# A change to a kernel

A Trainium2 kernel in raw Bass. Each change is traced through the code before it is run; then its result is given, and at the end why.

## The inputs

From the reference program:

~~~python
kernel_name = 'mk_xattn_ffn_d4_seqx_r8_d59ff1'
~~~

The reference program's inputs, by name, type and shape:

~~~text
x: float32 [4, 256, 128]
ctx_1024: float32 [4, 64, 128]
fside_SxS2_0: float32 [256, 64]
mask_BxS_bf1: bool [4, 256]
L0_xattn_Wq: float32 [128, 128]
L0_xattn_Wk: float32 [128, 128]
L0_xattn_Wv: float32 [128, 128]
L0_xattn_Wo: float32 [128, 128]
L0_ffn_Wr: float32 [128, 8]
L0_ffn_W1: float32 [8, 128, 512]
L0_ffn_W2: float32 [8, 512, 128]
L1_xattn_fm_w: float32 [8, 8]
L1_xattn_fm_b: float32 [8]
L1_xattn_fc_w: float32 [128, 256]
L1_xattn_fc_b: float32 [128]
L1_ffn_gate_w: float32 [16, 128]
L1_ffn_Wg: float32 [16, 512, 128]
L1_ffn_Wu: float32 [16, 512, 128]
L1_ffn_Wd: float32 [16, 128, 512]
L1_ffn_Sg: float32 [256, 128]
L1_ffn_Su: float32 [256, 128]
L1_ffn_Sd: float32 [128, 256]
L2_xattn_W_q: float32 [128, 128]
L2_xattn_W_k: float32 [128, 128]
L2_xattn_W_v: float32 [128, 128]
L2_xattn_W_o: float32 [128, 128]
L2_ffn_Wr: float32 [128, 16]
L2_ffn_Wg: float32 [16, 128, 64]
L2_ffn_Wu: float32 [16, 128, 64]
L2_ffn_Wd: float32 [16, 64, 128]
L2_ffn_Sg: float32 [128, 128]
L2_ffn_Su: float32 [128, 128]
L2_ffn_Sd: float32 [128, 128]
L3_xattn_Wq: float32 [16, 128, 64]
L3_xattn_Wk: float32 [16, 128, 64]
L3_xattn_Wv: float32 [16, 128, 64]
L3_xattn_Wo: float32 [1024, 128]
L3_ffn_router_w: float32 [8, 128]
L3_ffn_gate_w: float32 [8, 352, 128]
L3_ffn_up_w: float32 [8, 352, 128]
L3_ffn_down_w: float32 [8, 128, 352]
~~~

## The kernel

This version passes the check below. Parts that the changes do not touch are left out, as marked.

~~~python
import math
from contextlib import ExitStack
import concourse.bass as bass
from concourse import mybir
ALU = mybir.AluOpType
ACT = mybir.ActivationFunctionType
AX = mybir.AxisListType
F32 = mybir.dt.float32
# ... lines 9 to 14 stand in the diff
T = TOK // P
B = 4
KEYS = 64
BK = B * KEYS
H = 16
PAIRS = H // 2
# ... lines 21 to 24 left out
CLIP = 50.0
E = [8, 16, 16, 8]
CAP = [320, 128]
# ... lines 28 to 39 stand in the diff
          wr0, wr1, wr2, wr3, fw0, fw1, fw2, fw3, sh1, sh2, out):
    with ExitStack() as ctx:
        def sb(name, shape, dt=F32):
            return ctx.enter_context(nc.sbuf_tensor(name, shape, dt))
        sems = {}
        def S(name):
            if name not in sems:
                sems[name] = ctx.enter_context(nc.semaphore(name.replace(" ", "_")))
            return sems[name]
        bank = [ctx.enter_context(nc.psum_tensor(f"bank{i}", [P, 512], F32)) for i in range(8)]
# ... lines 50 to 57 left out
        ident = sb("ident", [P, P])
        hm8 = sb("hm8", [P, 16])
# ... lines 60 to 63 left out
        chan_i = sb("chan_i", [P, 1], I32)
# ... lines 65 to 81 left out
        w3 = wbig[:, 0:8 * F3_UNIT]
# ... lines 83 to 94 left out
        pr = sb("pr", [P, 2, H, KEYS])
# ... lines 96 to 99 left out
        on = sb("on", [P, 2, 256])
        onT = sb("onT", [P, 2, 256])
        hm4 = sb("hm4", [P, 4])
# ... lines 103 to 133 left out
        rq = sb("rq", [P, T * 16])
# ... lines 135 to 137 left out
        rm = sb("rm", [P, T])
# ... lines 139 to 154 stand in the diff
        sh1_sb = sb("sh1_sb", [P, 6, P])
# ... lines 156 to 158 left out
        eo = sb("eo", [P, 3, P])
# ... lines 160 to 180 stand in the diff
        own0 = sb("own0", [96, 4, 4, 16])
        tok_ab0 = sb("tok_ab0", [96, 2, 16])
        spread0 = sb("spread0", [96, 2, 8, 16])
        empty = sb("empty", [P, 20])
        to_row = sb("to_row", [P, 20], I32)
# ... lines 186 to 201 left out
        yd = nc.dram_tensor("choices0", (2 * TOK, D), F32, kind="Internal").ap()
# ... lines 203 to 205 left out
        slots = Vb[:, 0:BLOCKS * 2 * D].rearrange("p (b c) -> p b c", b=BLOCKS)
# ... lines 207 to 213 stand in the diff
        in_first = sb("in_first", [P, 8])
        to_more = sb("to_more", [P, 8])
        slot_hot = sb("slot_hot", [P, T, BLOCKS], BF16)
        more = sb("more", [P, BLOCKS * 8])
        in_block = kblk_bf[:, 0, 0:T * P].rearrange("p (t r) -> p t r", t=T)
# ... lines 219 to 224 left out
        ebf = sb("ebf", [P, BLOCKS])
        eoff = sb("eoff", [P, BLOCKS], I32)
# ... lines 227 to 252 left out
        def _(sp):
# ... lines 254 to 323 left out
            for e in range(5, 8):
                sp.dma_start(w3[:, e * F3_UNIT:(e + 1) * F3_UNIT], fw3[e]).then_inc(S("w3_in"), 16)
# ... lines 326 to 329 left out
            for e in range(5):
                sp.dma_start(w3[:, e * F3_UNIT:(e + 1) * F3_UNIT], fw3[e]).then_inc(S("w3_in"), 16)
            rowd3_t = rowd3.rearrange("(t p) c -> p t c", p=P)
            sp.wait_ge(S("attn_done"), 4)
# ... lines 334 to 339 stand in the diff
            step = [0]
            def chain(ins):
                ins.then_inc(S("pool_step"), 1)
                step[0] += 1
                pool.wait_ge(S("pool_step"), step[0])
            chain(pool.memset(neghalf[:, :], -0.5))
            chain(pool.memset(ident[:, :], 0.0))
            chain(pool.affine_select(out=ident[:, :], in_=ident[:, :], compare_op=ALU.not_equal, fill=1.0,
                                     base=0, pattern=[[-1, P]], channel_multiplier=1))
            chain(pool.memset(hm8[:, :], 1.0))
            chain(pool.affine_select(out=hm8[:, :], in_=hm8[:, :], compare_op=ALU.is_ge, fill=0.0,
                                     base=0, pattern=[[-8, 16]], channel_multiplier=1))
            pool.affine_select(out=hm8[:, :], in_=hm8[:, :], compare_op=ALU.is_ge, fill=0.0,
                               base=7, pattern=[[8, 16]], channel_multiplier=-1).then_inc(S("const"), 1)
            pool.wait_ge(S("const"), 1)
            def later_constants():
# ... lines 356 to 360 left out
                chain(pool.iota(odd64[:, :].rearrange("p (q r) -> p q r", r=2), pattern=[[0, 4], [64, 2]], base=0, channel_multiplier=0,
                                allow_small_or_imprecise_dtypes=True))
# ... lines 363 to 367 left out
                chain(pool.affine_select(out=tri_bf[:, :], in_=ones_bf[:, :], compare_op=ALU.is_ge, fill=0.0,
                                         base=0, pattern=[[1, P]], channel_multiplier=-1))
# ... lines 370 to 378 left out
                for m, nd in ((hm16, 16), (hm64, 64)):
                    nh = P // nd
                    chain(pool.memset(m[:, :], 1.0))
                    chain(pool.affine_select(out=m[:, :], in_=m[:, :], compare_op=ALU.is_ge, fill=0.0,
                                             base=0, pattern=[[-nd, nh]], channel_multiplier=1))
                    chain(pool.affine_select(out=m[:, :], in_=m[:, :], compare_op=ALU.is_ge, fill=0.0,
                                             base=nd - 1, pattern=[[nd, nh]], channel_multiplier=-1))
                chain(pool.iota(iota_row[:, :], pattern=[[1, P]], base=0, channel_multiplier=0,
                          allow_small_or_imprecise_dtypes=True))
                chain(pool.iota(iota_col[:, :], pattern=[[1, 1]], base=0, channel_multiplier=1,
                          allow_small_or_imprecise_dtypes=True))
# ... lines 390 to 396 stand in the diff
            def rsqrt_part(n, h):
# ... lines 398 to 514 left out
        def _(pe):
# ... lines 516 to 926 left out
            def experts0():
                def tokens(g):
                    pe.wait_ge(S("large"), g + 1)
# ... lines 930 to 937 stand in the diff
                    pe.matmul(bank[4 if g == 0 else 0][:, 0:10], spread0[:, g].rearrange("p a c -> p (a c)"), of_block[:, :],
# ... lines 939 to 943 left out
                def turn_in(p, blocks):
                    if p:
                        pe.wait_ge(S("x_Tc"), 2 * p)
# ... lines 947 to 952 left out
                def up(s):
                    e, m = divmod(s, 4)
                    if m == 0:
                        pe.wait_ge(S(f"w_in{e % 4}"), 16 * (e // 4 + 1))
                        pe.wait_ge(S("x_Tc"), e + 1)
                    if s >= 2:
                        pe.wait_ge(S("x_h"), s - 1)
                    cols = slice((e % 2) * CAP[0], (e % 2 + 1) * CAP[0])
                    pe.matmul(bank[s % 2][:, 0:CAP[0]], wring[:, e % 4, m * P:(m + 1) * P], xgT0[:, (e // 2) % 2, cols],
                              start=True, stop=True).then_inc(S("x_up"), 1)
                def down(s):
                    e, m = divmod(s, 4)
                    pe.wait_ge(S("x_h"), s + 1)
                    if m == 0 and e >= 2:
                        pe.wait_ge(S("yT0"), e - 1)
                    pe.matmul(bank[6 + e % 2][:, 0:CAP[0]], wring[:, e % 4, 512 + m * P:512 + (m + 1) * P], hh[:, s % 4, 0:CAP[0]],
                              start=(m == 0), stop=(m == 3)).then_inc(S("x_down"), 1)
# ... lines 970 to 996 left out
                def up(q, wg, wu, u):
                    r, cols = q % 2, slice((q % 2) * 512, (q % 2 + 1) * 512)
                    pe.wait_ge(S("h2"), q + (CREDIT - 1))
                    pe.matmul(bank[2 * r][:, :], wg, xnT[:, cols], start=True, stop=True)
                    if u is not None:
                        pe.matmul(bank[4 + r][:, :], pair_of[:, u, :, :].rearrange("p s m -> p (s m)"), gT3[:, cols],
                                  start=True, stop=True)
                    pe.matmul(bank[2 * r + 1][:, :], wu, xnT[:, cols], start=True, stop=True).then_inc(S("gu2"), 1)
                def down(q, wd):
                    pe.wait_ge(S("h2"), q + (CREDIT + 1))
                    pe.matmul(bank[6 + q % 2][:, :], wd, hh[:, q % 2, :], start=False, stop=False,
                              skip_group_check=True).then_inc(S("down2"), 1)
# ... lines 1009 to 1041 left out
            def experts3():
# ... lines 1043 to 1050 left out
                for t in range(T):
                    if t % 4 == 0:
                        pe.wait_ge(S("num_t"), 4 + t // 4 + 1)
# ... lines 1054 to 1063 stand in the diff
                    keep_busy(1, c)
                def turn_in(b):
                    k = b % 8
                    pe.wait_ge(S(f"gathered{k}"), 16 * (3 - k % 2) + (64 if k < 4 else 0) + 16 * (b // 8 + 1))
# ... lines 1068 to 1127 stand in the diff
                        turn_in(b + 2)
                    down(b)
            def shared1():
                def up(s, which):
                    m, n = s % 2, s // 2
                    if s >= 2:
                        pe.wait_ge(S("sg1") if which == 0 else S("h1"), s - 1)
                    mm = pe.matmul(bank[2 * m + which][:, :], sh1_sb[:, 2 * which + m, :], xnT[:, n * 512:(n + 1) * 512], start=True, stop=True)
                    if which == 1:
                        mm.then_inc(S("gu1"), 1)
                def down(t):
                    pe.wait_ge(S("h1"), 2 * (t // 4) + 2)
                    for m in range(2):
                        mm = pe.matmul(bank[6 + t // 4][:, (t % 4) * P:(t % 4 + 1) * P],
                                       hh[:, 2 * (t // 4) + m, (t % 4) * P:(t % 4 + 1) * P], sh1_sb[:, 4 + m, :],
                                       start=(m == 0), stop=(m == 1), skip_group_check=True)
                    if t % 4 == 3:
                        mm.then_inc(S("down1"), 1)
                return up, down
            def shared1_first():
                up, down = shared1()
# ... lines 1149 to 1151 left out
            def shared1_beside(i):
                up, down = shared1()
                for s, which in (((1, 0),), ((1, 1),), ((2, 0),), ((2, 1),), ((3, 0),), ((3, 1),), (), (), (), ())[i]:
                    up(s, which)
                for t in ((), (), (), (), (0,), (1,), (2, 3), (4, 5), (6, 7), ())[i]:
# ... lines 1157 to 1163 stand in the diff
                    pe.wait_ge(S("a_p"), g + 1)
                    for t in range(T):
                        pe.matmul(out, part(a_num[0], t, g), part(large[1], t, g), start=(t == 0), stop=False)
                    pe.wait_ge(S("num_t"), 2 + g + 1)
                    for t in range(1, T):
                        mm = pe.matmul(out, part(a_num[1], t, g), part(large[1], t, g), start=False, stop=(t == T - 1))
# ... lines 1170 to 1176 stand in the diff
                tokens(1)
                spread_rows(1)
                keep_busy(3, 0)
                def turn_in(e):
                    pe.wait_ge(S(f"gathered{e % 4}"), 16 * (3 - e % 2) + 16 * (e // 4 + 1))
                    pe.wait_ge(S("x_Tc"), 8 + e)
                    pe.transpose(bank[4][:, 0:P], xgr[:, e % XGR, 0:D], ident[:, :]).then_inc(S("x_T"), 1)
                def up_x(e):
                    pe.wait_ge(S(f"w_in{e % 4}"), 16 * (LOADS[1][e % 4] + e // 4 + 1))
# ... lines 1186 to 1239 left out
        def _(act):
            def copy(dst, src):
                return act.activation(dst, src, ACT.Copy)
# ... lines 1243 to 1406 left out
            def normed(layer):
                for c in range(2):
                    act.wait_ge(S("f_xT"), 2 * layer + c + 1)
                    copy(xnT[:, c * 512:(c + 1) * 512], bank[c][:, :]).then_inc(S("f_xTc"), 1)
# ... lines 1411 to 1416 left out
                act.activation(sg[0:k, s % 2, :], bank[2 * (s % 2)][0:k, :], func).then_inc(S(f"sg{layer}"), 1)
# ... lines 1418 to 1424 stand in the diff
                    if p >= 2:
                        act.wait_ge(S("x_up"), 8 * (p - 1))
                    n = (3 * P, 2 * P)[i]
                    copy(xgT0[:, p % 2, 3 * P * i:3 * P * i + n], bank[2 + i][:, 0:n]).then_inc(S("x_Tc"), 1)
                turned_in(0, 0)
                for s in range(32):
# ... lines 1431 to 1438 left out
                    act.activation(hh[:, s % 4, 0:CAP[0]], bank[s % 2][:, 0:CAP[0]], ACT.Relu).then_inc(S("x_h"), 1)
            def experts1():
# ... lines 1441 to 1446 left out
                for s in range(4):
# ... lines 1448 to 1454 stand in the diff
                    if e >= 2:
                        act.wait_ge(S("x_up"), 32 + e - 1)
                    copy(xgT[:, e % 2, :], bank[4][:, 0:P]).then_inc(S("x_Tc"), 1)
                def gelu(e):
                    act.wait_ge(S("x_gate"), e + 1)
                    if e >= 2:
                        act.wait_ge(S("x_h"), 32 + e - 1)
                    act.activation(sg[:, e % 2, :], bank[e % 2][:, :], ACT.Gelu).then_inc(S("x_sg"), 1)
# ... lines 1463 to 1473 left out
            def experts3():
                act.activation(table_try[:, :], neghalf[:, 0:1], ACT.Silu)
                act.wait_ge(S("slot_hot"), 1)
                act.activation(num3[:, :, 0, :], slot_hot[:, :, :], ACT.Copy, scale=tok_p1[:, 0:1]).then_inc(S("num_p"), 1)
                def turned_in(b):
                    act.wait_ge(S("x_T"), 24 + b + 1)
                    if b >= 2:
# ... lines 1481 to 1505 stand in the diff
                        turned_in(b + 2)
            def add_out(layer):
                for c in range(2):
                    act.wait_ge(S("f_sum"), c + 1)
                    copy(yT[:, c, :], bank[6 + c][:, :]).then_inc(S("f_yT"), 1)
# ... lines 1511 to 1531 left out
        def _(dve):
            step = [0]
            def chain(ins):
                ins.then_inc(S("dve_step"), 1)
                step[0] += 1
                dve.wait_ge(S("dve_step"), step[0])
# ... lines 1538 to 1557 left out
            def mask_keys0():
                dve.wait_ge(S("proj"), 1)
                dve.wait_ge(S("hm4"), 1)
                for half in range(2):
                    dve.tensor_tensor(
                        out=kb0[:, 2 * half:2 * half + 2, :, :],
                        in0=bank[0][:, half * P:(half + 1) * P].rearrange("p (b k) -> p b k", b=2).unsqueeze(2).broadcast_to([P, 2, 4, KEYS]),
                        in1=hm4[:, :].unsqueeze(1).unsqueeze(3).broadcast_to([P, 2, 4, KEYS]), op=ALU.mult).then_inc(S("kblk"), 1)
# ... lines 1566 to 1569 left out
                                    ).then_inc(S("kblk"), 1)
# ... lines 1571 to 1587 stand in the diff
                dve.tensor_copy(pair_block[:, :, 3:5], both[:, :, 4:6])
# ... lines 1589 to 1607 left out
            def values2():
                dve.wait_ge(S("vclear"), 2 + 1)
                dve.wait_ge(S("vproj"), 5 + 1)
                src = bank[1][:, :].rearrange("p (b j r s n) -> p b j r s n", b=B, j=4, r=2, s=2)
                for r in range(2):
                    for half in range(2):
                        rows, c0 = slice(64 * half, 64 * half + 64), 16 * r + 8 * half
# ... lines 1615 to 1824 left out
            def ev(t, layer):
                return t[:, 0:NP[layer]].rearrange("p (t e) -> p t e", t=T)
# ... lines 1827 to 1841 left out
            def route(layer):
# ... lines 1843 to 1879 left out
                split(ev(rq, 2), pres[:, :, :], [gparts[:, :, 16 * k:16 * k + 16] for k in range(3)])
                dve.sem_inc(S("gates"), 1)
                dve.wait_ge(S("gates_T"), 1)
                dve.tensor_copy(gT3[:, :], bank[4][0:48, :].bitcast(BF16)).then_inc(S("gT3"), 1)
# ... lines 1884 to 1898 stand in the diff
                        one_hots(large[0], hi, 24, g).then_inc(S("large"), 1)
                    else:
                        one_hots(small[1], hi, 8, g).then_inc(S("small"), 1)
                        one_hots(large[1], lo, 16, g).then_inc(S("large"), 1)
# ... lines 1903 to 1930 stand in the diff
                        cols, got = slice(10 * g, 10 * g + 10), bank[4 if g == 0 else 0][:, 0:10]
                        chain(dve.tensor_scalar(empty[:, cols], got, 0.0, float(1 << 20), ALU.is_equal, ALU.mult))
                        chain(dve.scalar_tensor_tensor(out=to_row[:, cols], in0=got, scalar=-1.0, in1=empty[:, cols],
                                                       op0=ALU.add, op1=ALU.add))
                        dve.tensor_scalar(from_row[:, cols], to_row[:, cols], TOK - 1, None, ALU.bitwise_and).then_inc(S("idx"), 1)
# ... lines 1936 to 1949 left out
            def places():
# ... lines 1951 to 1971 left out
                dve.tensor_tensor(slot_hot[:, :, :], slot_hi[:, :].unsqueeze(2).broadcast_to([P, T, BLOCKS]),
                                  num_i[:, 0:BLOCKS].unsqueeze(1).broadcast_to([P, T, BLOCKS]), ALU.is_equal).then_inc(S("slot_hot"), 1)
# ... lines 1974 to 1976 left out
                for h in range(2):
                    tiles = slice(4 * h, 4 * h + 4)
                    dve.tensor_tensor(in_block[:, tiles, :], of_slot[:, tiles].unsqueeze(2).broadcast_to([P, 4, P]),
                                      iota_row[:, :].unsqueeze(1).broadcast_to([P, 4, P]), ALU.is_equal).then_inc(S("num_t"), 1)
                mb = more[:, 0:56].rearrange("p (b e) -> p b e", e=8)
# ... lines 1982 to 1988 stand in the diff
                chain(dve.tensor_tensor(to_row[:, 0:BLOCKS], tile, empty[:, 0:BLOCKS], ALU.add))
                dve.tensor_scalar(from_row[:, 0:BLOCKS], to_row[:, 0:BLOCKS], TOK - 1, None, ALU.bitwise_and).then_inc(S("idx"), 1)
                chain(dve.tensor_scalar(empty[:, 0:BLOCKS], tok, 0.0, float(1 << 20), ALU.is_equal, ALU.mult))
                chain(dve.tensor_tensor(empty[:, 0:BLOCKS], empty[:, 0:BLOCKS], tile, ALU.add))
                dve.scalar_tensor_tensor(out=to_row[:, 0:BLOCKS], in0=tok, scalar=-1.0, in1=empty[:, 0:BLOCKS],
# ... lines 1994 to 2009 left out
                    dve.tensor_tensor(hh[:, s, :], bank[2 * (s % 2) + 1][:, :], sg[:, s % 2, :], ALU.mult).then_inc(S("h1"), 1)
# ... lines 2011 to 2037 stand in the diff
                                        room[:, 0:e].unsqueeze(1).broadcast_to([P, T, e]), ALU.is_le))
                chain(dve.tensor_tensor(fits[:, 0:n], fits[:, 0:n], tied[:, 0:n], ALU.mult))
                if layer == 0:
                    chain(dve.tensor_tensor(fits[:, 0:n], fits[:, 0:n], above[:, 0:n], ALU.add))
                    dve.tensor_tensor(taken[:, 0:n], fits[:, 0:n], r1[:, 0:n], ALU.mult).then_inc(S("taken"), 1)
                    dve.wait_ge(S("slot_ranks"), 1)
                    chain(dve.tensor_tensor(ev(fits, 0), bank[5][:, 0:n].rearrange("p (t e) -> p t e", t=T),
                                            odd64[:, :].unsqueeze(1).broadcast_to([P, T, 8]), ALU.add))
                    chain(dve.tensor_tensor(fits[:, 0:n], fits[:, 0:n], taken[:, 0:n], ALU.mult))
                else:
# ... lines 2048 to 2054 stand in the diff
                r = s % 2
# ... lines 2056 to 2063 left out
            def experts0():
                def gate(k, p, rows, e, src, last=True):
                    dst = eo0[rows, 5 * (p % 2) + k, :]
                    ins = dve.tensor_scalar(dst, src[rows, :], gathered0(rows, 5 * p + k, slice(D + e, D + e + 1)), None, ALU.mult)
# ... lines 2068 to 2103 left out
                    dve.tensor_tensor(hh[:, e % 2, :], bank[2 + e % 2][:, :], sg[:, e % 2, :], ALU.mult).then_inc(S("x_h"), 1)
# ... lines 2105 to 2115 left out
            def experts2():
                for s in range(2):
                    product(2, s, s, P)
                for q in range(2, 18):
# ... lines 2120 to 2136 stand in the diff
                        hidden(b + 1)
                    finish(b)
            def add_out(layer):
                for c in range(2):
                    dve.wait_ge(S("f_out"), c + 1)
                    ins = dve.tensor_tensor(x[:, 4 * c:4 * c + 4, :], bank[c][:, :].rearrange("p (t d) -> p t d", t=4),
# ... lines 2143 to 2152 left out
            dve.tensor_reduce(hm4[:, :], hm8[:, :].rearrange("p (i j) -> p j i", i=4), AX.X, ALU.add).then_inc(S("hm4"), 1)
# ... lines 2154 to 2194 left out
    def down3(w, rows=128):
# ... lines 2196 to 2236 left out
~~~

## The check

Each version is built for the chip and then run in the instruction-level simulator with its race detector on. The run must end, and the outputs must be finite and agree with the reference within bounds. A version can fail by a data race, a semaphore race, a deadlock, NaN or inf, wrong values, a read of memory that it has not written, or a refusal by the build. The simulator fills memory that was never written with NaN and refuses most reads of bytes that still belong to an earlier tile.

## Change 1, to the kernel above

~~~diff
--- before.py
+++ after.py
@@ -9,6 +9,7 @@
 BF16 = mybir.dt.bfloat16
 I32 = mybir.dt.int32
 U8 = mybir.dt.uint8
+U16 = mybir.dt.uint16
 P = 128
 D = 128
 TOK = 1024
@@ -28,12 +29,14 @@
 CREDIT = 2
 N_SUB = 8
 DIGITS = 10
+HALF_DIGITS = 5
+HALF_KEY = 15
 W_COLS = [512 + 512, 3 * 512, 3 * 128]
 F3_I = 352
 F3_UNIT = 2 * F3_I + 3 * 128
 F3_CHUNKS = ((0, 128), (128, 128), (256, 96))
 BLOCKS = 15
-HT0 = 0
+MORE_LOADS = [10, 10, 6, 6]
 XGR = 6
 WMAX = 3 * 512
 def build(nc, x_in, ctxT, fside, qmask, aw0, aw1, fmT, fmb, fcb, aw2, aw3,
@@ -139,16 +142,20 @@
         rr = sb("rr", [P, T])
         ones_bf = sb("ones_bf", [P, P], BF16)
         tri_bf = sb("tri_bf", [P, P], BF16)
-        kstep = sb("kstep", [P, DIGITS, 8], I32)
-        best = sb("best", [P, 2, 16, 8])
-        cand = sb("cand", [P, 16, 8], I32)
-        ind = sb("ind", [P, T, 16 * 7], BF16)
+        kstep = sb("kstep", [P, HALF_DIGITS, 8])
+        best = sb("best", [P, 2, 8, 16])
+        cand = sb("cand", [P, 7, 16], U16)
+        ind = sb("ind", [P, T, 7 * 16], BF16)
+        key_i = sb("key_i", [P, 2, P], I32)
+        key_high = sb("key_high", [P, P], U16)
+        key_low = sb("key_low", [P, P])
+        key_rest = sb("key_rest", [P, P], U16)
+        past = sb("past", [P, P])
         above = sb("above", [P, P], BF16)
         tied = sb("tied", [P, P], BF16)
         taken = sb("taken", [P, P], BF16)
         room = sb("room", [P, 16])
         fits = sb("fits", [P, P])
-        slotc = sb("slotc", [P, P])
         sg = sb("sg", [P, 2, 512])
         hh = PT[:, :, :, :].rearrange("p a b n -> p (a b) n")
         yT = sb("yT", [P, 2, 512])
@@ -160,21 +167,27 @@
         xgr = sb("xgr", [P, XGR, D + 16])
         sl_i = sb("sl_i", [P, 3, P], I32)
         num_i = sb("num_i", [P, 24], I32)
+        digits_bf = sb("digits_bf", [P, 2, P], BF16)
+        num_bf = sb("num_bf", [P, 24, 8], BF16)
+        tile8 = sb("tile8", [P, T, 8], BF16)
         tok_p1 = sb("tok_p1", [P, 1])
         tile128 = sb("tile128", [P, T])
         row8 = sb("row8", [P, 8])
+        row4_i = sb("row4_i", [P, 1], I32)
+        row4 = sb("row4", [P, 8])
+        four_block = sb("four_block", [96, 12])
         lg_bf = lg[:, :, :, :].bitcast(BF16).rearrange("p j h k -> p j (h k)")
         kblk_bf = kblk[:, :, :].bitcast(BF16)
-        small = [v.rearrange("p (t e c) -> p t e c", t=T, e=e) for v, e in ((kblk_bf[:, 1, 0:T * 8 * 16], 8), (lg_bf[:, 0, 0:T * P], 16))]
-        large = [v.rearrange("p (t e c) -> p t e c", t=T, e=e) for v, e in ((kblk_bf[:, 0, 0:T * 8 * 24], 8), (kblk_bf[:, 0, :], 16))]
-        b_num = lg_bf[:, 1, :].rearrange("p (t s k e c) -> p t s k e c", t=T, s=2, k=2, e=4)
-        a_num = [v.rearrange("p (t e c) -> p t e c", t=T, e=16) for v in (kblk_bf[:, 1, 0:T * P], lg_bf[:, 1, 0:T * P])]
+        small = [v.rearrange("p (t g c e) -> p g t c e", t=T, g=2, e=e) for v, e in ((kblk_bf[:, 1, 0:T * 8 * 16], 4), (lg_bf[:, 0, 0:T * P], 8))]
+        large = [v.rearrange("p (t g c e) -> p g t c e", t=T, g=2, e=e) for v, e in ((kblk_bf[:, 0, 0:T * 8 * 24], 4), (kblk_bf[:, 0, :], 8))]
+        b_num = lg_bf[:, 1, :].rearrange("p (t s k c e) -> p s k t c e", t=T, s=2, k=2, e=4)
+        a_num = [v.rearrange("p (t g c e) -> p g t c e", t=T, g=2, e=8) for v in (kblk_bf[:, 1, 0:T * P], lg_bf[:, 1, 0:T * P])]
         own = sb("own", [P, 16, 16])
         tok_ab1 = sb("tok_ab1", [64, 2, 16])
         spread1 = sb("spread1", [64, 2, 8, 16])
         idx = sb("idx", [P, 16], I32)
         second = sb("second", [P, T * 8])
-        tile_of = sb("tile_of", [P, T * 8])
+        tile_of = sb("tile_of", [P, T * 8], BF16)
         odd64 = sb("odd64", [P, 8])
         of_four = sb("of_four", [96, 4])
         of_block = sb("of_block", [96, 10])
@@ -207,7 +220,6 @@
         rowpad = sb("rowpad", [P, D])
         yrows = lg[:, :, :, :].rearrange("p j h k -> p (j h k)")[:, 0:BLOCKS * P].rearrange("p (b d) -> p b d", b=BLOCKS)
         h3 = hh[:, 0:2, 0:3 * P]
-        hT3 = pr[:, :, :, :].rearrange("p j h k -> p j (h k)")[:, :, 0:3 * P]
         x3T = xaT
         oh_bf = sb("oh_bf", [P, T * 8], BF16)
         k128 = sb("k128", [P, 8])
@@ -334,6 +346,15 @@
             sp.dma_start(rowd3_t[:, :, D:2 * D], x[:, :, :]).then_inc(S("rows_in"), 16)
             sp.wait_ge(S("f_xn"), 4 * T)
             sp.dma_start(rowd3_t[:, :, 0:D], xn[:, :, :]).then_inc(S("rows_in"), 16)
+            sp.wait_ge(S("block_experts"), 1)
+            _, more_experts = nc.values_load_multi_w_load_instructions(eoff[0:1, 0:BLOCKS - 8], engines=(mybir.EngineType.SP,),
+                                                                       min_val=0, max_val=7)
+            for o in range(BLOCKS - 8):
+                sp.wait_ge(S("x_down"), 48 + o + 1)
+                if o >= 4:
+                    sp.wait_ge(S("x_gate3"), 8 + (o - 4) + 1)
+                sp.dma_start(w3[:, o * F3_UNIT:(o + 1) * F3_UNIT], fw3[bass.ds(more_experts[o], 1)].rearrange("e p n -> p (e n)")
+                             ).then_inc(S(f"w_in{o % 4}"), 16)
             sp.wait_ge(S("out_done"), 16 * BLOCKS)
         @block.gpsimd
         def _(pool):
@@ -390,7 +411,9 @@
                 chain(pool.iota(rev[:, :], pattern=[[-1, 16]], base=16, channel_multiplier=0,
                           allow_small_or_imprecise_dtypes=True))
                 chain(pool.iota(chan_i[:, :], pattern=[[1, 1]], base=0, channel_multiplier=1))
-                chain(pool.iota(kstep[:, :, :], pattern=[[0, DIGITS], [1, 8]], base=0, channel_multiplier=0))
+                for i in range(HALF_DIGITS):
+                    chain(pool.iota(kstep[:, i, :], pattern=[[8 ** (HALF_DIGITS - 1 - i), 8]], base=0, channel_multiplier=0,
+                                    allow_small_or_imprecise_dtypes=True))
                 chain(pool.tensor_copy(ident_bf[:, :], ident[:, :]))
                 pool.iota(pair_id, pattern=[[2, 8], [1, 2], [0, 64]], base=0, channel_multiplier=0,
                           allow_small_or_imprecise_dtypes=True).then_inc(S("const"), 1)
@@ -930,8 +953,8 @@
                     pe.wait_ge(S("b_p"), g + 1)
                     pe.wait_ge(S("num_t"), g + 1)
                     for t in range(T):
-                        mm = pe.matmul(bank[5 if g == 0 else 1][0:96, 0:P], large[0][:, t, 4 * g:4 * g + 4, :].rearrange("p e c -> p (e c)"),
-                                       b_num[:, t, g].rearrange("p k e c -> p (k e c)"), start=(t == 0), stop=(t == T - 1))
+                        mm = pe.matmul(bank[5 if g == 0 else 1][0:96, 0:P], large[0][:, g, t].rearrange("p c e -> p (c e)"),
+                                       b_num[:, g, :, t], start=(t == 0), stop=(t == T - 1))
                     mm.then_inc(S("tok_mm"), 1)
                 def spread_rows(g):
                     pe.wait_ge(S("spread"), g + 1)
@@ -1054,10 +1077,6 @@
                     mm = pe.matmul(bank[4][:, 0:2 * BLOCKS], in_block[:, t, :], num3[:, t].rearrange("p k b -> p (k b)"),
                                    start=(t == 0), stop=(t == T - 1))
                 mm.then_inc(S("tok_mm"), 1)
-                pe.wait_ge(S("block_experts"), 1)
-                _, base = nc.values_load_multi_w_load_instructions(
-                    eoff[0:1, 0:BLOCKS - 8], engines=(mybir.EngineType.PE,), min_val=0, max_val=7 * F3_UNIT,
-                    skip_runtime_bounds_check_because="each offset is the smaller of a count and 7, times F3_UNIT")
                 pe.wait_ge(S("w3_in"), 16 * 8)
                 pe.wait_ge(S("pos"), 1)
                 for c in range(2, 7):
@@ -1068,60 +1087,35 @@
                     if b >= 2:
                         pe.wait_ge(S("x_Tc"), 24 + b - 1)
                     pe.transpose(bank[b % 2][:, 0:P], slots[:, b, 0:P], ident[:, :]).then_inc(S("x_T"), 1)
-                def up_first(b):
+                def up(b):
+                    if b >= 8:
+                        pe.wait_ge(S(f"w_in{b % 4}"), 16 * (MORE_LOADS[b % 4] + (b - 8) // 4 + 1))
                     pe.wait_ge(S("x_Tc"), 24 + b + 1)
                     if b >= 2:
                         pe.wait_ge(S("x_sg"), 16 + b - 1)
                     for m, (c, k) in enumerate(F3_CHUNKS):
-                        mm = pe.matmul(bank[2 + b % 2][0:k, m * P:(m + 1) * P], w3[:, b * F3_UNIT + c:b * F3_UNIT + c + k],
-                                       x3T[:, b % 2, :], start=True, stop=True)
+                        at = (b % 8) * F3_UNIT + c
+                        mm = pe.matmul(bank[2 + b % 2][0:k, m * P:(m + 1) * P], w3[:, at:at + k], x3T[:, b % 2, :], start=True, stop=True)
                     mm.then_inc(S("x_gate3"), 1)
                     if b >= 2:
                         pe.wait_ge(S("x_h"), 48 + b - 1)
                     for m, (c, k) in enumerate(F3_CHUNKS):
-                        at = b * F3_UNIT + F3_I + c
+                        at = (b % 8) * F3_UNIT + F3_I + c
                         mm = pe.matmul(bank[4 + b % 2][0:k, m * P:(m + 1) * P], w3[:, at:at + k], x3T[:, b % 2, :], start=True, stop=True)
                     mm.then_inc(S("x_up"), 1)
-                def up_more(b):
-                    at = base[b - 8]
-                    pe.wait_ge(S("x_Tc"), 24 + b + 1)
-                    pe.wait_ge(S("x_sg"), 16 + b - 1)
-                    pe.matmul(bank[2 + b % 2][:, 0:F3_I], x3T[:, b % 2, :], w3[:, bass.ds(at, F3_I)], start=True, stop=True)
-                    pe.wait_ge(S("x_h"), 48 + b - 1)
-                    pe.matmul(bank[4 + b % 2][:, 0:F3_I], x3T[:, b % 2, :], w3[:, bass.ds(at + F3_I, F3_I)],
-                              start=True, stop=True).then_inc(S("x_up"), 1)
-                def up(b):
-                    up_first(b) if b < 8 else up_more(b)
-                def turn_hidden(b):
+                def down(b):
                     pe.wait_ge(S("x_h"), 48 + b + 1)
-                    if b == 8:
-                        pe.wait_ge(S("eo"), 36 + 7)
-                    else:
-                        pe.wait_ge(S("x_hTc"), HT0 + b - 8)
+                    if b >= 2:
+                        pe.wait_ge(S("eo"), 36 + b - 1)
                     for m, (c, k) in enumerate(F3_CHUNKS):
-                        mm = pe.transpose(bank[6][0:k, m * P:(m + 1) * P], h3[:, b % 2, c:c + k], ident[:, :])
-                    mm.then_inc(S("x_hT"), 1)
-                def down(b):
-                    at = b * F3_UNIT if b < 8 else base[b - 8]
-                    if b < 8:
-                        pe.wait_ge(S("x_h"), 48 + b + 1)
-                        if b >= 2:
-                            pe.wait_ge(S("eo"), 36 + b - 1)
-                    else:
-                        pe.wait_ge(S("x_hTc"), HT0 + b - 8 + 1)
-                        pe.wait_ge(S("eo"), 36 + b)
-                    out3 = bank[6 + b % 2 if b < 8 else 7][:, 0:D]
-                    src = h3 if b < 8 else hT3
-                    for m, (c, k) in enumerate(F3_CHUNKS):
-                        mm = pe.matmul(out3, src[0:k, b % 2, m * P:(m + 1) * P], w3[0:k, bass.ds(at + (2 * F3_I + c), D)],
+                        at = (b % 8) * F3_UNIT + 2 * F3_I + c
+                        mm = pe.matmul(bank[6 + b % 2][:, 0:D], h3[0:k, b % 2, m * P:(m + 1) * P], w3[0:k, at:at + D],
                                        start=(m == 0), stop=(m == 2))
                     mm.then_inc(S("x_down"), 1)
                 turn_in(0)
                 up(0)
                 turn_in(1)
                 for b in range(BLOCKS):
-                    if b >= 8:
-                        turn_hidden(b)
                     if b + 1 < BLOCKS:
                         up(b + 1)
                     if b + 2 < BLOCKS:
@@ -1157,7 +1151,7 @@
                     down(t)
             def experts1():
                 def part(v, t, g):
-                    return v[:, t, 8 * g:8 * g + 8].rearrange("p e c -> p (e c)")
+                    return v[:, g, t].rearrange("p c e -> p (c e)")
                 def tokens(g):
                     out = bank[5 + g][0:64, 0:P]
                     pe.wait_ge(S("large"), 2 + g + 1)
@@ -1170,7 +1164,7 @@
                     mm.then_inc(S("tok_mm"), 1)
                 def spread_rows(g):
                     pe.wait_ge(S("spread"), 2 + g + 1)
-                    pe.matmul(bank[4 if g == 0 else 7][:, 0:8], spread1[:, g].rearrange("p a b -> p (a b)"), hm8[0:64, 0:8],
+                    pe.matmul(bank[4 if g == 0 else 7][:, 0:8], spread1[:, g].rearrange("p a b -> p (a b)"), row8[0:64, :],
                               start=True, stop=True).then_inc(S("idx_mm"), 1)
                 tokens(0)
                 spread_rows(0)
@@ -1418,7 +1412,7 @@
             def experts0():
                 for g in range(2):
                     act.wait_ge(S("small"), g + 1)
-                    act.activation(b_num[:, :, g, 0], small[0][:, :, 4 * g:4 * g + 4, :], ACT.Copy, scale=tok_p1[:, 0:1]
+                    act.activation(b_num[:, g, 0], small[0][:, g], ACT.Copy, scale=tok_p1[:, 0:1]
                                    ).then_inc(S("b_p"), 1)
                 def turned_in(p, i):
                     act.wait_ge(S("x_T"), 2 * p + i + 1)
@@ -1448,7 +1442,7 @@
                     gelu1(s)
                 for g in range(2):
                     act.wait_ge(S("small"), 2 + g + 1)
-                    act.activation(a_num[0][:, :, 8 * g:8 * g + 8], small[1][:, :, 8 * g:8 * g + 8], ACT.Copy, scale=tok_p1[:, 0:1]
+                    act.activation(a_num[0][:, g], small[1][:, g], ACT.Copy, scale=tok_p1[:, 0:1]
                                    ).then_inc(S("a_p"), 1)
                 def turned_in(e):
                     act.wait_ge(S("x_T"), 8 + e + 1)
@@ -1481,25 +1475,15 @@
                         act.wait_ge(S("x_up"), 48 + b - 1)
                     copy(x3T[:, b % 2, :], bank[b % 2][:, 0:P]).then_inc(S("x_Tc"), 1)
                 def silu(b):
-                    if b < 8:
-                        act.wait_ge(S("x_gate3"), b + 1)
-                    else:
-                        act.wait_ge(S("x_up"), 48 + b + 1)
+                    act.wait_ge(S("x_gate3"), b + 1)
                     if b >= 2:
                         act.wait_ge(S("x_h"), 48 + b - 1)
-                    n = 3 * P if b < 8 else F3_I
+                    n = 3 * P
                     act.activation(sg[:, b % 2, 0:n], bank[2 + b % 2][:, 0:n], ACT.Silu).then_inc(S("x_sg"), 1)
-                def turned_hidden(b):
-                    act.wait_ge(S("x_hT"), HT0 + b - 8 + 1)
-                    if b >= 10:
-                        act.wait_ge(S("x_down"), 48 + b - 1)
-                    copy(hT3[:, b % 2, :], bank[6][:, 0:3 * P]).then_inc(S("x_hTc"), 1)
                 turned_in(0)
                 silu(0)
                 turned_in(1)
                 for b in range(BLOCKS):
-                    if b >= 8:
-                        turned_hidden(b)
                     if b + 1 < BLOCKS:
                         silu(b + 1)
                     if b + 2 < BLOCKS:
@@ -1571,17 +1555,22 @@
             def setup():
                 dve.wait_ge(S("const"), 2)
                 dve.tensor_scalar(sgn_i[:, :], chan_i[:, :], 3, 1, ALU.logical_shift_right, ALU.bitwise_and).then_inc(S("dve_step"), 1)
+                dve.tensor_scalar(row4_i[:, :], chan_i[:, :], 2, 7, ALU.logical_shift_right, ALU.bitwise_and).then_inc(S("dve_step"), 1)
+                dve.wait_ge(S("dve_step"), step[0] + 2)
                 dve.tensor_scalar(chan_i[:, :], chan_i[:, :], 15, None, ALU.bitwise_and).then_inc(S("dve_step"), 1)
-                for i in range(DIGITS):
-                    dve.tensor_scalar(kstep[:, i, :], kstep[:, i, :], 3 * (DIGITS - 1 - i), None,
-                                      ALU.logical_shift_left).then_inc(S("dve_step"), 1)
-                step[0] += 2 + DIGITS
+                step[0] += 3
                 dve.wait_ge(S("dve_step"), step[0])
                 chain(dve.tensor_copy(mod16[:, :], chan_i[:, :]))
+                dve.tensor_copy(num_bf[:, :, :], num_i[:, :].unsqueeze(2).broadcast_to([P, 24, 8]))
+                dve.tensor_copy(tile8[:, :, :], tile128[:, :].unsqueeze(2).broadcast_to([P, T, 8]))
                 chain(dve.tensor_scalar(mod8_i[:, :], chan_i[:, :], 7, None, ALU.bitwise_and))
                 dve.tensor_tensor(row8[:, :], num_i[:, 0:8], mod8_i[:, 0:1].broadcast_to([P, 8]), ALU.is_equal)
-                dve.tensor_reduce(of_four[:, :], hm8[0:96, 0:12].rearrange("p (e b) -> p e b", b=3), AX.X, ALU.add)
-                both = hm8[0:96, 0:12].rearrange("p (q b) -> p q b", b=6)
+                chain(dve.tensor_tensor(row4[:, :], num_i[:, 0:8], row4_i[:, 0:1].broadcast_to([P, 8]), ALU.is_equal))
+                chain(dve.tensor_reduce(of_four[:, :], row8[0:96, :].rearrange("p (b e) -> p e b", e=4), AX.X, ALU.add))
+                dve.wait_ge(S("hm4"), 1)
+                chain(dve.tensor_tensor(four_block[:, :].rearrange("p (e b) -> p e b", e=4), of_four[:, :].unsqueeze(2).broadcast_to([96, 4, 3]),
+                                        hm4[0:96, 0:3].unsqueeze(1).broadcast_to([96, 4, 3]), ALU.mult))
+                both = four_block[:, :].rearrange("p (q b) -> p q b", b=6)
                 pair_block = of_block[:, :].rearrange("p (q b) -> p q b", b=5)
                 dve.tensor_copy(pair_block[:, :, 0:2], both[:, :, 0:2])
                 dve.tensor_tensor(pair_block[:, :, 2:3], both[:, :, 2:3], both[:, :, 3:4], ALU.add)
@@ -1884,15 +1873,16 @@
             def index_lists(layer):
                 n, e, na = NP[layer], E[layer], (24, 8)[layer]
                 si, hi, lo = [ev(sl_i[:, k, :], layer) for k in range(3)]
-                chain(dve.tensor_copy(sl_i[:, 0, 0:n], slotc[:, 0:n]))
                 dve.tensor_scalar(lo, si, 15, None, ALU.bitwise_and)
                 chain(dve.tensor_scalar(hi, si, 4, None, ALU.logical_shift_right))
+                chain(dve.tensor_copy(digits_bf[:, :, 0:n], sl_i[:, 1:3, 0:n]))
+                hi, lo = [ev(digits_bf[:, k, :], layer) for k in range(2)]
                 ng = e // 2
                 def group(v, g):
                     return v[:, :, ng * g:ng * g + ng]
                 def one_hots(dst, digit, c, g):
-                    return dve.tensor_tensor(group(dst, g), group(digit, g).unsqueeze(3).broadcast_to([P, T, ng, c]),
-                                             num_i[:, 0:c].unsqueeze(1).unsqueeze(1).broadcast_to([P, T, ng, c]), ALU.is_equal)
+                    return dve.tensor_tensor(dst[:, g], group(digit, g).unsqueeze(2).broadcast_to([P, T, c, ng]),
+                                             num_bf[:, 0:c, 0:ng].unsqueeze(1).broadcast_to([P, T, c, ng]), ALU.is_equal)
                 def digits(g):
                     if layer == 0:
                         one_hots(small[0], lo, 16, g).then_inc(S("small"), 1)
@@ -1903,28 +1893,28 @@
                 def tiles(g):
                     dve.wait_ge(S("small"), 2 * layer + g + 1)
                     if layer == 0:
-                        ins = dve.tensor_tensor(b_num[:, :, g, 1], group(small[0], g),
-                                                group(ev(tile_of, 0), g).unsqueeze(3).broadcast_to([P, T, 4, 16]), ALU.mult)
+                        ins = dve.tensor_tensor(b_num[:, g, 1], small[0][:, g],
+                                                group(ev(tile_of, 0), g).unsqueeze(2).broadcast_to([P, T, 16, 4]), ALU.mult)
                     else:
-                        ins = dve.tensor_tensor(group(a_num[1], g), group(small[1], g),
-                                                tile128[:, :].unsqueeze(2).unsqueeze(3).broadcast_to([P, T, 8, 8]), ALU.mult)
+                        ins = dve.tensor_tensor(a_num[1][:, g], small[1][:, g],
+                                                tile8[:, :, :].unsqueeze(2).broadcast_to([P, T, 8, 8]), ALU.mult)
                     ins.then_inc(S("num_t"), 1)
                 def spread_out(g):
                     dve.wait_ge(S("tok_mm"), 2 * layer + g + 1)
                     if layer == 0:
-                        rows, tok = 96, bank[5 if g == 0 else 1][0:96, 0:128].rearrange("p (k e c) -> p k e c", k=2, e=4)
+                        rows, tok = 96, bank[5 if g == 0 else 1][0:96, 0:128].rearrange("p (k c e) -> p k e c", k=2, e=4)
                         chain(dve.tensor_tensor(own0[:, 2 * g:2 * g + 2], tok,
                                                 of_four[:, :].unsqueeze(1).unsqueeze(3).broadcast_to([96, 2, 4, 16]), ALU.mult))
                         chain(dve.tensor_reduce(tok_ab0[:, g, :], own0[:, 2 * g:2 * g + 2].rearrange("p k e c -> p c (k e)"), AX.X, ALU.add))
-                        dst, ab = spread0[:, g], tok_ab0[:, g, :]
+                        dst, ab, which = spread0[:, g], tok_ab0[:, g, :], row4[0:96, :]
                     else:
-                        rows, tok = 64, bank[5 + g][0:64, 0:128].rearrange("p (e b) -> p e b", e=8)
+                        rows, tok = 64, bank[5 + g][0:64, 0:128].rearrange("p (b e) -> p e b", e=8)
                         mine = own[0:64, 8 * g:8 * g + 8, :]
-                        chain(dve.tensor_tensor(mine, tok, hm8[0:64, 0:8].unsqueeze(2).broadcast_to([64, 8, 16]), ALU.mult))
+                        chain(dve.tensor_tensor(mine, tok, row8[0:64, :].unsqueeze(2).broadcast_to([64, 8, 16]), ALU.mult))
                         chain(dve.tensor_reduce(tok_ab1[:, g, :], mine.rearrange("p e b -> p b e"), AX.X, ALU.add))
-                        dst, ab = spread1[:, g], tok_ab1[:, g, :]
+                        dst, ab, which = spread1[:, g], tok_ab1[:, g, :], hm8[0:64, 0:8]
                     dve.tensor_tensor(dst, ab.unsqueeze(1).broadcast_to([rows, 8, 16]),
-                                      row8[0:rows, :].unsqueeze(2).broadcast_to([rows, 8, 16]), ALU.mult).then_inc(S("spread"), 1)
+                                      which.unsqueeze(2).broadcast_to([rows, 8, 16]), ALU.mult).then_inc(S("spread"), 1)
                 def rows_of(g):
                     dve.wait_ge(S("idx_mm"), 2 * layer + g + 1)
                     if layer == 0:
@@ -1982,7 +1972,7 @@
                 chain(dve.tensor_tensor(mb, upto[:, :].unsqueeze(1).broadcast_to([P, 7, 8]),
                                         num_i[:, 0:7].unsqueeze(2).broadcast_to([P, 7, 8]), ALU.is_le))
                 chain(dve.tensor_reduce(ebf[:, 0:7], mb, AX.X, ALU.add))
-                dve.tensor_scalar(eoff[:, 0:7], ebf[:, 0:7], 7.0, float(F3_UNIT), ALU.min, ALU.mult).then_inc(S("block_experts"), 1)
+                dve.tensor_scalar(eoff[:, 0:7], ebf[:, 0:7], 7.0, None, ALU.min).then_inc(S("block_experts"), 1)
                 dve.wait_ge(S("tok_mm"), 5)
                 tok, tile = bank[4][:, 0:BLOCKS], bank[4][:, BLOCKS:2 * BLOCKS]
                 chain(dve.tensor_scalar(empty[:, 0:BLOCKS], tok, -1.0, None, ALU.add))
@@ -2011,27 +2001,41 @@
             def search(layer):
                 n, e = NP[layer], E[layer]
                 cap = float(CAP[layer])
-                gates = ev(rq, layer)
-                chain(dve.memset(best[:, 0, 0:e, 0:1], 0.0))
+                gates_i = rq[:, 0:n].bitcast(I32)
+                chain(dve.tensor_scalar(key_i[:, 0, 0:n], gates_i, HALF_KEY, None, ALU.logical_shift_right))
+                chain(dve.tensor_copy(key_high[:, 0:n], key_i[:, 0, 0:n]))
+                chain(dve.memset(best[:, 0, 0:1, 0:e], 0.0))
+                keys = key_high
                 for i in range(DIGITS):
-                    now, nxt = best[:, i % 2, 0:e, :], best[:, (i + 1) % 2, 0:e, :]
-                    chain(dve.tensor_tensor(cand[:, 0:e, 1:8], now[:, :, 0:1].bitcast(I32).broadcast_to([P, e, 7]),
-                                            kstep[:, i, 1:8].unsqueeze(1).broadcast_to([P, e, 7]), ALU.bitwise_or))
-                    dve.tensor_tensor(ind[:, :, 0:7 * e].rearrange("p t (e k) -> p t e k", k=7),
-                                      gates.unsqueeze(3).broadcast_to([P, T, e, 7]),
-                                      cand[:, 0:e, 1:8].bitcast(F32).unsqueeze(1).broadcast_to([P, T, e, 7]),
+                    now, nxt = best[:, i % 2, :, 0:e], best[:, (i + 1) % 2, :, 0:e]
+                    if i == HALF_DIGITS:
+                        chain(dve.tensor_tensor(ev(past, layer), ev(key_high, layer), now[:, 0:1, :].broadcast_to([P, T, e]), ALU.subtract))
+                        chain(dve.scalar_tensor_tensor(out=past[:, 0:n], in0=past[:, 0:n], scalar=float(1 << HALF_KEY), in1=key_low[:, 0:n],
+                                                       op0=ALU.mult, op1=ALU.add))
+                        chain(dve.memset(best[:, i % 2, 0:1, 0:e], 1.0))
+                        chain(dve.tensor_scalar(key_rest[:, 0:n], past[:, 0:n], 65535.0, 0.0, ALU.min, ALU.max))
+                        keys = key_rest
+                    chain(dve.tensor_tensor(cand[:, :, 0:e], now[:, 0:1, :].broadcast_to([P, 7, e]),
+                                            kstep[:, i % HALF_DIGITS, 1:8].unsqueeze(2).broadcast_to([P, 7, e]), ALU.add))
+                    dve.tensor_tensor(ind[:, :, 0:7 * e].rearrange("p t (k e) -> p t k e", k=7),
+                                      ev(keys, layer).unsqueeze(2).broadcast_to([P, T, 7, e]),
+                                      cand[:, :, 0:e].unsqueeze(1).broadcast_to([P, T, 7, e]),
                                       ALU.is_ge).then_inc(S("compared"), 1)
+                    if i == 0:
+                        chain(dve.tensor_scalar(key_i[:, 1, 0:n], gates_i, (1 << HALF_KEY) - 1, None, ALU.bitwise_and))
+                    if i == 2:
+                        chain(dve.tensor_scalar(key_low[:, 0:n], key_i[:, 1, 0:n], 1.0, None, ALU.add))
                     if layer == 0 and i == 1:
                         dve.tensor_scalar(pair_of[:, :, :, :], pair_id, mod16[0:48, 0:1], None, ALU.is_equal)
                     if layer == 1:
                         shared1_beside(i)
                     dve.wait_ge(S("counted"), DIGITS * layer + i + 1)
-                    chain(dve.scalar_tensor_tensor(out=now[:, :, 1:8], in0=bank[4][:, 0:7 * e].rearrange("p (e k) -> p e k", k=7),
-                                                   scalar=cap, in1=cand[:, 0:e, 1:8].bitcast(F32), op0=ALU.is_ge, op1=ALU.mult))
-                    chain(dve.tensor_reduce(nxt[:, :, 0:1], now, AX.X, ALU.max))
-                thr = best[:, DIGITS % 2, 0:e, 0:1].rearrange("p e k -> p (e k)").unsqueeze(1).broadcast_to([P, T, e])
-                dve.tensor_tensor(ev(above, layer), gates, thr, ALU.is_gt)
-                dve.tensor_tensor(ev(tied, layer), gates, thr, ALU.is_equal).then_inc(S("tied"), 1)
+                    chain(dve.scalar_tensor_tensor(out=now[:, 1:8, :], in0=bank[4][:, 0:7 * e].rearrange("p (k e) -> p k e", k=7),
+                                                   scalar=cap, in1=cand[:, :, 0:e], op0=ALU.is_ge, op1=ALU.mult))
+                    chain(dve.tensor_reduce(nxt[:, 0:1, :].rearrange("p k e -> p e k"), now.rearrange("p k e -> p e k"), AX.X, ALU.max))
+                thr = best[:, DIGITS % 2, 0:1, 0:e].broadcast_to([P, T, e])
+                dve.tensor_tensor(ev(above, layer), ev(key_rest, layer), thr, ALU.is_gt)
+                dve.tensor_tensor(ev(tied, layer), ev(key_rest, layer), thr, ALU.is_equal).then_inc(S("tied"), 1)
                 dve.wait_ge(S("tie_ranks"), layer + 1)
                 chain(dve.tensor_scalar(room[:, 0:e], bank[4][:, 0:e], -1.0, cap, ALU.mult, ALU.add))
                 chain(dve.tensor_tensor(ev(fits, layer), bank[5][:, 0:n].rearrange("p (t e) -> p t e", t=T),
@@ -2048,7 +2052,7 @@
                     dve.tensor_tensor(taken[:, 0:n], fits[:, 0:n], above[:, 0:n], ALU.add).then_inc(S("taken"), 1)
                     dve.wait_ge(S("slot_ranks"), 2)
                     chain(dve.tensor_tensor(fits[:, 0:n], bank[5][:, 0:n], taken[:, 0:n], ALU.mult))
-                chain(dve.tensor_scalar(slotc[:, 0:n], fits[:, 0:n], -1.0, None, ALU.add))
+                chain(dve.tensor_scalar(sl_i[:, 0, 0:n], fits[:, 0:n], -1.0, None, ALU.add))
             def product(layer, q, s, k):
                 dve.wait_ge(S(f"down{layer}"), q + 1)
                 dve.wait_ge(S(f"sg{layer}"), q + 1)
@@ -2120,17 +2124,15 @@
                     gated_product(q)
             def experts3():
                 def hidden(b):
-                    n = 3 * P if b < 8 else F3_I
+                    n = 3 * P
                     dve.wait_ge(S("x_sg"), 16 + b + 1)
                     dve.wait_ge(S("x_up"), 48 + b + 1)
-                    if 2 <= b < 10:
+                    if b >= 2:
                         dve.wait_ge(S("x_down"), 48 + b - 1)
-                    if b >= 10:
-                        dve.wait_ge(S("x_hT"), HT0 + b - 9)
                     dve.tensor_tensor(h3[:, b % 2, 0:n], bank[4 + b % 2][:, 0:n], sg[:, b % 2, 0:n], ALU.mult).then_inc(S("x_h"), 1)
                 def finish(b):
                     dve.wait_ge(S("x_down"), 48 + b + 1)
-                    dve.tensor_tensor(yrows[:, b, :], bank[6 + b % 2 if b < 8 else 7][:, 0:D], slots[:, b, P:2 * P], ALU.add).then_inc(S("eo"), 1)
+                    dve.tensor_tensor(yrows[:, b, :], bank[6 + b % 2][:, 0:D], slots[:, b, P:2 * P], ALU.add).then_inc(S("eo"), 1)
                 hidden(0)
                 for b in range(BLOCKS):
                     if b + 1 < BLOCKS:
~~~

### Trace

1. Hunks in order.
   - Constants: `U16`, `HALF_DIGITS`, `HALF_KEY` and `MORE_LOADS` arrive, `HT0` goes.
   - Buffers: `kstep`, `best`, `cand`, `ind` and the key buffers are new or reshaped; `slotc` goes; `digits_bf`, `num_bf`, `tile8`, `row4`, `four_block` arrive.
   - Views: `small`, `large` and `a_num` become (t g c e) orders, `b_num` becomes (t s k c e); `hT3` goes.
   - SP: seven loads of expert weights into `w3`, counted on `w_in{o%4}`.
   - Pool: `kstep` is written by five iotas.
   - PE: new operand slices in the layer 0 and layer 1 token matmuls, `row8` in layer 1, and one `up`/`down` path in layer 3.
   - ACT: the same slices, and one `silu` path.
   - DVE: `setup`, `index_lists`, `eoff`, `search`, `hidden` and `finish`.

2. Reloading `w3`. For o=0, SP waits `x_down` >= 49, which is `down(0)`. PE matmuls complete in program order, so `up(0)` has also finished with slot 0. For o=3 the wait is 52. For o=6 it is 55, with `x_gate3` >= 11, the gate of block 10. Block 10 waited for load 2 on `w_in2`, so loads 2 and 6 never share that semaphore in flight. Does `up(8)` deadlock? It is issued in trip b=7, after `down(6)`; load 0 needs only `down(0)`. Last trip: `up(14)` reads slot 6, load 6 needs `down(6)`, and no cycle forms. `up` waits 16*(MORE_LOADS+1) for b=8 and 16*(MORE_LOADS+2) for b=12. The earlier totals 10, 10, 6, 6 depend partly on omitted loads.

3. The rest of layer 3. `up(b)` waits `x_sg` 16+b-1 before rewriting bank 2+b%2 and `x_h` 48+b-1 before bank 4+b%2. `down(b)` waits `eo` 36+b-1, meaning `finish(b-2)`, before bank 6+b%2. At b=8 that is 43, seven finished blocks, so bank 6 is free. `hidden(8)` waits `x_down` 55, so `down(6)` has read `h3` slot 0. `silu(14)` waits `x_gate3` 15, and PE now increments for every b. The removed `x_hT` and `x_hTc` waits go together with their increments. `eoff` now holds 0 to 7, matching `max_val=7`, and SP waits for `block_experts`.

4. Search, first half. `key_high` is bits>>15 of a gate; the old 30-bit search already limited keys below 2^30, so it fits 15 bits. `kstep[:, 0, j]` is 4096*j and `kstep[:, 4, j]` is j. Candidates stay at or below 32767, exact in U16 and in fp32. PE sums columns whatever their (k e) order, and bank 4 is read back as `"p (k e) -> p k e"`. Each result is ordered by `counted` and `chain`.

5. Search, second half. At i=5, `now` is `best[:, 1]`. `past` = (high - best)*32768 + low + 1. Equal high gives 1 to 32768; greater gives at least 32769, clamped to 65535; smaller gives at most 0, clamped to 0. The base is set to 1.0 after the subtraction, through `chain`. `key_low` is made at i=2 from `key_i[:, 1]`, made at i=0. After i=9 the answer is in `best[:, 0]`, which `DIGITS % 2` names. This search is equivalent.

6. Digits. An untaken slot is -1, so `hi` is 2^28-1, which as bf16 matches none of 0 to 23. `lo` is written without its own chain, but `hi` follows it and is awaited. The Trainium skill says one intervening Vector operation removes the stale read. Operand ranks are 4 with the partition, and `small`, `large`, `a_num` and `b_num` sizes come out as 1024, 1536 or 2048 elements, filling their ranges. The rhs `b_num[:, g, :, t]` is left as [P, 2, 16, 4] against 128 output columns: equal element counts and one contiguous run. Whether the builder wants equal ranks is not shown.

7. Layer 1 rows. The stationary operand is (c e) with c=8, e=8, so partition p = 8c+e. `row8` selects e = p%8 and `hm8[0:64, 0:8]` selects c = p//8. `own` uses `row8`, the spread uses `hm8`, and the final matmul uses `row8`. With capacity 128, c is the full high digit. This is right.

8. Layer 0 rows. The stationary operand is `large[0][:, g, t].rearrange("p c e -> p (c e)")` with c=24, e=4, so p = 4*hi + e. `of_four` folds `row8` over j=4b+e and gives p%4 = e: right. `row4` gives (p>>2)&7 = hi%8: right. The 128-row block is hi//8, so `of_block` must select p//32.
   The old mapping confirms this: p = 24e+hi, and `hm8` index p//8 = 3e+hi//8.

9. What does `hm4[0:96, 0:3]` select? The writer is `dve.tensor_reduce(hm4[:, :], hm8[:, :].rearrange("p (i j) -> p j i", i=4), AX.X, ALU.add)`. The column of `hm8` is 4i+j, i is summed, and `hm8[p, m]` is 1 where p//8 = m, from `pattern=[[-8, 16]]`. So `hm4[p, j]` is 1 where (p//8)%4 = j, not where p//32 = j.
   - p=8 (hi=2, e=0): block 0 is needed, column 1 is set.
   - p=24 (hi=6, e=0): block 0 is needed, column 3 is set, outside 0:3, so the row selects nothing.
   - p=40 (hi=10, e=0): block 1 is needed, (5)%4 = 1 is set.
   - p=72 (hi=18, e=0): block 2 is needed, (9)%4 = 1 is set.

10. Consequence. hi = 2, 10 and 18 all have hi%8 = 2 and all reach column 1, so `spread_rows` adds up to three encoded token numbers in one index. Columns 0 and 2 get nothing there. Rows with hi%8 of 6 or 7 are lost for every block. The copies into `pair_block` only fold columns 2 and 3 and cannot undo this. `rows_of` turns sums into `to_row` and masks `from_row` with `TOK - 1`: gather rows stay in range but name wrong tokens, and zeros become `empty`. Many picked tokens lose their expert's output.

11. Could this show otherwise first? The new `dve.wait_ge(S("hm4"), 1)` in `setup` needs the reduce issued earlier on DVE; the call order is left out. The initial contents of `choices0`, which decide whether unwritten rows give NaN, are left out too. `num_bf`, `tile8` and `four_block` are written before use on the printed lines, though the writer of `tile128` is omitted.

12. Weighing. The certain fault is the block mask of layer 0: modulo 4 of p//8 where p//32 is needed, on every schedule and any data. It yields finite but wrong index lists. NaN from unwritten choice rows and a refusal of the unflattened rhs remain only possible. The forecast is wrong values.

Verdict before the run: it gives wrong values (chance of passing: 6 in 100).

### Result

The version failed with a data race.

~~~text
RaceCondition: Single-core race (core 0)
WRITE(choices0) without proper synchronization with prior op WRITE(choices0) that updates sent0 to 80, but this WRITE only waited on sent0 >= 0. Both are SDMA packets (numbered per (queue, engine) ring, over the whole run, in the order their producers registered them): prior is packet #24 on SWDGE queue 0 (qPoolDynamic) engine 9; current is packet #25 on SWDGE queue 0 (qPoolDynamic) engine 1: different SDMA engines of one queue, and nothing but a waited semaphore orders packets across engines. Remedy: wait the earlier DMA's semaphore before issuing the later one, or keep every packet of one de [cut]
Prior Instruction I-467 :  PL DMACopy out=[dt.float32@choices0_set:[[128, 2048], [1, 128]]] in=[dt.float32@eo0_set+512:[[1280, 128], [1, 128]], dt.int32@to_row_set+4:[[20, 128], [1, 1]], R[Pool_val_2047_465]] queue=qPoolDynamic mode=Copy oob_is_err=False cce_op=AluOpType.bypass single_packet=False ant_dge_precooked=False  update:S[sent0]+=16
Current Instruction I-471 :  PL DMACopy out=[dt.float32@choices0_set:[[128, 2048], [1, 128]]] in=[dt.float32@eo0_set+640:[[1280, 128], [1, 128]], dt.int32@to_row_set+5:[[20, 128], [1, 1]], R[Pool_val_2047_469]] queue=qPoolDynamic mode=Copy oob_is_err=False cce_op=AluOpType.bypass single_packet=False ant_dge_precooked=False  update:S[sent1]+=16
~~~

## Trying a fix

Steps 9 and 10 found this fault. Their summed indices are `to_row` columns 4 (I-467, prior, `sent0` to 80) and 5 (I-471, current, `sent1`): likely one `choices0` row named twice, written by packet #24 on engine 9 and #25 on engine 1. Sound lists name distinct rows.

~~~diff
--- before.py
+++ after.py
@@ -1568,7 +1568,8 @@
                 chain(dve.tensor_tensor(row4[:, :], num_i[:, 0:8], row4_i[:, 0:1].broadcast_to([P, 8]), ALU.is_equal))
                 chain(dve.tensor_reduce(of_four[:, :], row8[0:96, :].rearrange("p (b e) -> p e b", e=4), AX.X, ALU.add))
-                dve.wait_ge(S("hm4"), 1)
+                of_32 = own0[:, 0, 0, 0:3]
+                chain(dve.tensor_reduce(of_32, hm8[0:96, 0:12].rearrange("p (b i) -> p b i", i=4), AX.X, ALU.add))
                 chain(dve.tensor_tensor(four_block[:, :].rearrange("p (e b) -> p e b", e=4), of_four[:, :].unsqueeze(2).broadcast_to([96, 4, 3]),
-                                        hm4[0:96, 0:3].unsqueeze(1).broadcast_to([96, 4, 3]), ALU.mult))
+                                        of_32.unsqueeze(1).broadcast_to([96, 4, 3]), ALU.mult))
                 both = four_block[:, :].rearrange("p (q b) -> p q b", b=6)
                 pair_block = of_block[:, :].rearrange("p (q b) -> p q b", b=5)
~~~

Summing four adjacent `hm8` columns selects p//32, so each slot reaches its own block and destination rows become distinct again. `own0` serves as chained scratch before `spread_out` rewrites it, and no space is added. `hm8` is complete under the `const` wait. The layer 1 lists and the `w3` reloads, which rest partly on omitted counts, come later in the run and could hide a second fault, but their printed arithmetic holds. Chance of passing: 83 in 100.

The patched version passed the check.

The run confirms the mask repair: the race is gone and the outputs agree with the reference in the simulator, the patched version not having been run on a chip. It does not show which row the two scatters shared, and the scatter lines are left out. The patch cures the index lists and adds no order between scatters. It drops only the `hm4` wait in `setup`; a small buffer of its own could replace the `own0` scratch.

## Why change 1 failed

Deciding rule, from the message and the Trainium skill's page "DMA: Bandwidth & Descriptors": sharing one queue does not order writes on different DMA engines; waiting on the earlier DMA's semaphore before issuing the later one does. Two scatters with no wait or explicit drain between them are therefore safe only while their destination rows differ.

Before the change, the `hm8` mask with p = 24·e + hi gave every taken slot its own index, so each token and choice had its own row. A chip would be harmed by the faulty mask: wrong tokens by the code's arithmetic, and an undefined winner on a shared row.

The trace in hindsight. Steps 9 and 10 reach the faulty mask and its sums. Step 10 then stops at "name wrong tokens" and checks only the gather side, that `from_row` stays in range. It never asks whether the rows that `to_row` addresses are still distinct. Step 12 concludes "finite but wrong index lists" and ranks only NaN and a build refusal as alternatives, so a race between the scatters was never considered.

The message shows `to_row` as the index of writes into `choices0`. Once sums replace unique numbers, two columns can name one row, and the detector stops before outputs are compared. The sizes of step 6 and the masks of steps 7 and 8 recount correctly. Step 2 places `up(14)` in the last trip, but it is issued in trip b=13, the last but one; its conclusion stands.

Step 6's open question about the rhs rank is answered: the failing version was built and ran as far as the scatters, and the patched version keeps the same operand and agreed with the reference.

To carry over. When a change corrupts an index list that feeds a scatter, or several with no wait between them, check whether destinations are still distinct, within each scatter and across them: duplicates can surface as a write race before any value is compared.
